# Layer 0 front layer-norm statistics for batches 1 to 3, moved from VectorE to ScalarE

A Trainium2 kernel in raw Bass, reviewed for correctness before it was run.

## The reference

~~~python
import numpy as np
import jax
import jax.numpy as jnp
def _softmax(x, axis=-1):
    return jax.nn.softmax(x, axis=axis)
def _gelu(x):
    return jax.nn.gelu(x, approximate=True)
def _silu(x):
    return jax.nn.silu(x)
def _sigmoid(x):
    return jax.nn.sigmoid(x)
def _layernorm(x, axis=-1, eps=1e-05):
    m = jnp.mean(x, axis=axis, keepdims=True)
    v = jnp.var(x, axis=axis, keepdims=True)
    return (x - m) / jnp.sqrt(v + eps)
def _scatter_add(tgt, idx, src, axis=0):
    return tgt.at[idx].add(src)
def _segment_sum(src, seg, n):
    return jax.ops.segment_sum(src, seg, n)
kernel_name = 'mk_sandwich_d2_jaxref_r8_1cc07a'
def setup_inputs(seed: int=0):
    np.random.seed(seed)
    _w = jnp.asarray
    def _L0_attn_setup():
        import jax, jax.numpy as jnp
        import numpy as np
        HIDDEN = 512
        NUM_HEADS = 32
        HEAD_DIM = HIDDEN // NUM_HEADS
        B, S = (2, 128)
        def _alibi_slopes(n):
            start = 2.0 ** (-2.0 ** (-(np.log2(n) - 3)))
            return np.array([start ** (i + 1) for i in range(n)], dtype=np.float32)
        key = jax.random.key(seed)
        k1, k2, k3, k4 = jax.random.split(key, 4)
        hidden_states = jax.random.normal(k1, (B, S, HIDDEN), jnp.float32)
        Wq = jax.random.normal(k2, (HIDDEN, HIDDEN), jnp.float32) * 0.02
        Wkv = jax.random.normal(k3, (HIDDEN, 2 * HEAD_DIM), jnp.float32) * 0.02
        Wo = jax.random.normal(k4, (HIDDEN, HIDDEN), jnp.float32) * 0.02
        return {'hidden_states': hidden_states, 'Wq': Wq, 'Wkv': Wkv, 'Wo': Wo}
    _L0_attn_in = _L0_attn_setup()
    def _L0_ffn_setup():
        import jax, jax.numpy as jnp
        import numpy as np
        BLOCK = 32
        def _dequantize(q_scales, q_vals):
            OUT, n_blocks = q_scales.shape
            codes = q_vals.astype(jnp.float32) - 128.0
            w = q_scales[:, :, None] * codes
            return w.reshape(OUT, n_blocks * BLOCK)
        key = jax.random.key(seed)
        k1, k2, k3, k4 = jax.random.split(key, 4)
        B, S, IN, OUT = (2, 512, 512, 512)
        n_blocks = IN // BLOCK
        x = jax.random.normal(k1, (B, S, IN), dtype=jnp.float32)
        q_scales = jax.random.uniform(k2, (OUT, n_blocks), dtype=jnp.float32) * 0.05
        q_vals = jax.random.randint(k3, (OUT, n_blocks, BLOCK), 0, 32, dtype=jnp.int32)
        bias = jax.random.normal(k4, (OUT,), dtype=jnp.float32)
        return {'x': x, 'q_scales': q_scales, 'q_vals': q_vals, 'bias': bias}
    _L0_ffn_in = _L0_ffn_setup()
    def _L1_attn_setup():
        import jax, jax.numpy as jnp
        import numpy as np
        HIDDEN = 512
        N_HEADS = 32
        KV_HEADS = 8
        HEAD_DIM = 128
        LOW_RANK = 64
        TOP_K_ROPE = 32
        ROPE_THETA = 10000.0
        B, S = (2, 256)
        GROUPS = N_HEADS // KV_HEADS
        _half = HEAD_DIM // 2
        _m = np.ones(_half, dtype=bool)
        _m[:TOP_K_ROPE] = False
        _m = np.concatenate([_m, _m])
        NOPE_MASK = np.tile(_m, KV_HEADS)
        ROPE_IDX = jnp.asarray(np.where(~NOPE_MASK)[0])
        NOPE_IDX = jnp.asarray(np.where(NOPE_MASK)[0])
        R_DIM = int((~NOPE_MASK).sum())
        C_DIM = LOW_RANK * KV_HEADS
        def _rope_tables(seq_len, dtype):
            inv_freq = 1.0 / ROPE_THETA ** (np.arange(0, HEAD_DIM, 2, dtype=np.float32) / HEAD_DIM)
            pos = np.arange(seq_len, dtype=np.float32)
            freqs = np.outer(pos, inv_freq)
            emb = np.concatenate([freqs, freqs], axis=-1)
            return (jnp.asarray(np.cos(emb), dtype), jnp.asarray(np.sin(emb), dtype))
        def _rotate_half(x):
            x1, x2 = (x[..., :HEAD_DIM // 2], x[..., HEAD_DIM // 2:])
            return jnp.concatenate([-x2, x1], axis=-1)
        key = jax.random.key(seed)
        ks = jax.random.split(key, 7)
        s = 0.02
        return {'hidden_states': jax.random.normal(ks[0], (B, S, HIDDEN), jnp.float32), 'Wq': jax.random.normal(ks[1], (N_HEADS * HEAD_DIM, HIDDEN), jnp.float32) * s, 'Wkr': jax.random.normal(ks[2], (R_DIM, HIDDEN), jnp.float32) * s, 'Wdk': jax.random.normal(ks[3], (C_DIM, HIDDEN), jnp.float32) * s, 'Wupk': jax.random.normal(ks[4], (KV_HEADS * HEAD_DIM - R_DIM, C_DIM), jnp.float32) * s, 'Wupv': jax.random.normal(ks[5], (KV_HEADS * HEAD_DIM, C_DIM), jnp.float32) * s, 'Wo': jax.random.normal(ks[6], (HIDDEN, N_HEADS * HEAD_DIM), jnp.float32) * s}
    _L1_attn_in = _L1_attn_setup()
    def _L1_ffn_setup():
        import jax, jax.numpy as jnp
        import numpy as np
        _TRIPLES = [(1, 2, 3), (1, 4, 5), (1, 7, 6), (2, 4, 6), (2, 5, 7), (3, 4, 7), (3, 6, 5)]
        def _oct_struct():
            S = np.zeros((8, 8, 8), np.float32)
            S[0, 0, 0] = 1.0
            for i in range(1, 8):
                S[0, i, i] = 1.0
                S[i, 0, i] = 1.0
                S[i, i, 0] = -1.0
            for a, b, c in _TRIPLES:
                for x, y, z in ((a, b, c), (b, c, a), (c, a, b)):
                    S[x, y, z] = 1.0
                    S[y, x, z] = -1.0
            return jnp.asarray(S)
        S_OCT = _oct_struct()
        N_EMBD = 512
        HIDDEN = 1366
        def ternary_dequant(W):
            scale = jnp.mean(jnp.abs(W))
            Wq = scale * jnp.clip(jnp.round(W / scale), -1.0, 1.0)
            return W + jax.lax.stop_gradient(Wq - W)
        def oct_ternary_linear(xp, W):
            Wq = ternary_dequant(W)
            M = jnp.einsum('jik,jod->koid', S_OCT, Wq)
            return jnp.einsum('...id,koid->...ko', xp, M)
        key = jax.random.key(seed)
        k1, k2, k3, k4 = jax.random.split(key, 4)
        B, T = (2, 256)
        d8, h8 = (N_EMBD // 8, HIDDEN // 8)
        std_in = 1.0 / np.sqrt(N_EMBD)
        std_h = 1.0 / np.sqrt(HIDDEN)
        return {'x': jax.random.normal(k1, (B, T, N_EMBD), jnp.float32), 'w_gate': jax.random.normal(k2, (8, h8, d8), jnp.float32) * std_in, 'w_up': jax.random.normal(k3, (8, h8, d8), jnp.float32) * std_in, 'w_down': jax.random.normal(k4, (8, d8, h8), jnp.float32) * std_h}
    _L1_ffn_in = _L1_ffn_setup()
    _d = {'L0_attn_hidden_states': _L0_attn_in['hidden_states'], 'L0_attn_Wq': _L0_attn_in['Wq'], 'L0_attn_Wkv': _L0_attn_in['Wkv'], 'L0_attn_Wo': _L0_attn_in['Wo'], 'L0_ffn_q_scales': _L0_ffn_in['q_scales'], 'L0_ffn_q_vals': _L0_ffn_in['q_vals'], 'L0_ffn_bias': _L0_ffn_in['bias'], 'L1_attn_Wq': _L1_attn_in['Wq'], 'L1_attn_Wkr': _L1_attn_in['Wkr'], 'L1_attn_Wdk': _L1_attn_in['Wdk'], 'L1_attn_Wupk': _L1_attn_in['Wupk'], 'L1_attn_Wupv': _L1_attn_in['Wupv'], 'L1_attn_Wo': _L1_attn_in['Wo'], 'L1_ffn_w_gate': _L1_ffn_in['w_gate'], 'L1_ffn_w_up': _L1_ffn_in['w_up'], 'L1_ffn_w_down': _L1_ffn_in['w_down']}
    _x0 = _d['L0_attn_hidden_states']
    _d['L0_attn_hidden_states'] = jax.random.normal(jax.random.fold_in(jax.random.key(seed), 1), (4, 512, 512), dtype=_x0.dtype)
    del _x0
    return _d
def reference(L0_attn_hidden_states, L0_attn_Wq, L0_attn_Wkv, L0_attn_Wo, L0_ffn_q_scales, L0_ffn_q_vals, L0_ffn_bias, L1_attn_Wq, L1_attn_Wkr, L1_attn_Wdk, L1_attn_Wupk, L1_attn_Wupv, L1_attn_Wo, L1_ffn_w_gate, L1_ffn_w_up, L1_ffn_w_down):
    def _L0_attn_ref(hidden_states, Wq, Wkv, Wo):
        import jax, jax.numpy as jnp
        import numpy as np
        HIDDEN = 512
        NUM_HEADS = 32
        HEAD_DIM = HIDDEN // NUM_HEADS
        B, S = (2, 128)
        def _alibi_slopes(n):
            start = 2.0 ** (-2.0 ** (-(np.log2(n) - 3)))
            return np.array([start ** (i + 1) for i in range(n)], dtype=np.float32)
        b, s, h = hidden_states.shape
        scale = HEAD_DIM ** (-0.5)
        q = (hidden_states @ Wq).reshape(b, s, NUM_HEADS, HEAD_DIM)
        kv = hidden_states @ Wkv
        k, v = (kv[..., :HEAD_DIM], kv[..., HEAD_DIM:])
        scores = jnp.einsum('bqhd,bkd->bhqk', q, k) * scale
        pos = jnp.arange(s)
        slopes = jnp.asarray(_alibi_slopes(NUM_HEADS))
        bias = slopes[:, None, None] * (pos[None, None, :] - pos[None, :, None]).astype(jnp.float32)
        causal = pos[None, :] <= pos[:, None]
        scores = jnp.where(causal[None, None], scores + bias[None], -jnp.inf)
        attn = jax.nn.softmax(scores, axis=-1)
        out = jnp.einsum('bhqk,bkd->bqhd', attn, v).reshape(b, s, h)
        return out @ Wo
    def _L0_ffn_ref(x, q_scales, q_vals, bias):
        import jax, jax.numpy as jnp
        import numpy as np
        BLOCK = 32
        def _dequantize(q_scales, q_vals):
            OUT, n_blocks = q_scales.shape
            codes = q_vals.astype(jnp.float32) - 128.0
            w = q_scales[:, :, None] * codes
            return w.reshape(OUT, n_blocks * BLOCK)
        W = _dequantize(q_scales, q_vals)
        out = jnp.einsum('bsi,oi->bso', x, W) + bias
        return out
    def _L1_attn_ref(hidden_states, Wq, Wkr, Wdk, Wupk, Wupv, Wo):
        import jax, jax.numpy as jnp
        import numpy as np
        HIDDEN = 512
        N_HEADS = 32
        KV_HEADS = 8
        HEAD_DIM = 128
        LOW_RANK = 64
        TOP_K_ROPE = 32
        ROPE_THETA = 10000.0
        B, S = (2, 256)
        GROUPS = N_HEADS // KV_HEADS
        _half = HEAD_DIM // 2
        _m = np.ones(_half, dtype=bool)
        _m[:TOP_K_ROPE] = False
        _m = np.concatenate([_m, _m])
        NOPE_MASK = np.tile(_m, KV_HEADS)
        ROPE_IDX = jnp.asarray(np.where(~NOPE_MASK)[0])
        NOPE_IDX = jnp.asarray(np.where(NOPE_MASK)[0])
        R_DIM = int((~NOPE_MASK).sum())
        C_DIM = LOW_RANK * KV_HEADS
        def _rope_tables(seq_len, dtype):
            inv_freq = 1.0 / ROPE_THETA ** (np.arange(0, HEAD_DIM, 2, dtype=np.float32) / HEAD_DIM)
            pos = np.arange(seq_len, dtype=np.float32)
            freqs = np.outer(pos, inv_freq)
            emb = np.concatenate([freqs, freqs], axis=-1)
            return (jnp.asarray(np.cos(emb), dtype), jnp.asarray(np.sin(emb), dtype))
        def _rotate_half(x):
            x1, x2 = (x[..., :HEAD_DIM // 2], x[..., HEAD_DIM // 2:])
            return jnp.concatenate([-x2, x1], axis=-1)
        bsz, q_len, _ = hidden_states.shape
        dt = hidden_states.dtype
        q = (hidden_states @ Wq.T).reshape(bsz, q_len, N_HEADS, HEAD_DIM).transpose(0, 2, 1, 3)
        k_r0 = hidden_states @ Wkr.T
        key_flat = jnp.zeros((bsz, q_len, KV_HEADS * HEAD_DIM), dt).at[..., ROPE_IDX].set(k_r0)
        k = key_flat.reshape(bsz, q_len, KV_HEADS, HEAD_DIM).transpose(0, 2, 1, 3)
        cos, sin = _rope_tables(q_len, dt)
        cos, sin = (cos[None, None], sin[None, None])
        q = q * cos + _rotate_half(q) * sin
        k = k * cos + _rotate_half(k) * sin
        k_r = k.transpose(0, 2, 1, 3).reshape(bsz, q_len, KV_HEADS * HEAD_DIM)[..., ROPE_IDX]
        c_kv = hidden_states @ Wdk.T
        k_c = c_kv @ Wupk.T
        v = (c_kv @ Wupv.T).reshape(bsz, q_len, KV_HEADS, HEAD_DIM).transpose(0, 2, 1, 3)
        key_full = jnp.zeros((bsz, q_len, KV_HEADS * HEAD_DIM), dt).at[..., NOPE_IDX].set(k_c).at[..., ROPE_IDX].set(k_r)
        k = key_full.reshape(bsz, q_len, KV_HEADS, HEAD_DIM).transpose(0, 2, 1, 3)
        k = jnp.repeat(k, GROUPS, axis=1)
        v = jnp.repeat(v, GROUPS, axis=1)
        scale = 1.0 / jnp.sqrt(jnp.asarray(HEAD_DIM, dt))
        scores = jnp.einsum('bhqd,bhkd->bhqk', q, k) * scale
        causal = jnp.tril(jnp.ones((q_len, q_len), bool))
        scores = jnp.where(causal[None, None], scores, jnp.asarray(-1000000000.0, dt))
        attn = jax.nn.softmax(scores, axis=-1)
        out = jnp.einsum('bhqk,bhkd->bhqd', attn, v)
        out = out.transpose(0, 2, 1, 3).reshape(bsz, q_len, N_HEADS * HEAD_DIM)
        return out @ Wo.T
    def _L1_ffn_ref(x, w_gate, w_up, w_down):
        import jax, jax.numpy as jnp
        import numpy as np
        _TRIPLES = [(1, 2, 3), (1, 4, 5), (1, 7, 6), (2, 4, 6), (2, 5, 7), (3, 4, 7), (3, 6, 5)]
        def _oct_struct():
            S = np.zeros((8, 8, 8), np.float32)
            S[0, 0, 0] = 1.0
            for i in range(1, 8):
                S[0, i, i] = 1.0
                S[i, 0, i] = 1.0
                S[i, i, 0] = -1.0
            for a, b, c in _TRIPLES:
                for x, y, z in ((a, b, c), (b, c, a), (c, a, b)):
                    S[x, y, z] = 1.0
                    S[y, x, z] = -1.0
            return jnp.asarray(S)
        S_OCT = _oct_struct()
        N_EMBD = 512
        HIDDEN = 1366
        def ternary_dequant(W):
            scale = jnp.mean(jnp.abs(W))
            Wq = scale * jnp.clip(jnp.round(W / scale), -1.0, 1.0)
            return W + jax.lax.stop_gradient(Wq - W)
        def oct_ternary_linear(xp, W):
            Wq = ternary_dequant(W)
            M = jnp.einsum('jik,jod->koid', S_OCT, Wq)
            return jnp.einsum('...id,koid->...ko', xp, M)
        B, T, D = x.shape
        xp = x.reshape(B, T, 8, D // 8)
        gate = oct_ternary_linear(xp, w_gate).reshape(B, T, -1)
        up = oct_ternary_linear(xp, w_up).reshape(B, T, -1)
        h = jax.nn.silu(gate) * up
        hp = h.reshape(B, T, 8, h.shape[-1] // 8)
        out = oct_ternary_linear(hp, w_down).reshape(B, T, D)
        return out
    x = L0_attn_hidden_states
    x = x + _layernorm(_L0_attn_ref(_layernorm(x, axis=-1), L0_attn_Wq, L0_attn_Wkv, L0_attn_Wo), axis=-1)
    x = x + _layernorm(_L0_ffn_ref(_layernorm(x, axis=-1), L0_ffn_q_scales, L0_ffn_q_vals, L0_ffn_bias), axis=-1)
    x = x + _layernorm(_L1_attn_ref(_layernorm(x, axis=-1), L1_attn_Wq, L1_attn_Wkr, L1_attn_Wdk, L1_attn_Wupk, L1_attn_Wupv, L1_attn_Wo), axis=-1)
    x = x + _layernorm(_L1_ffn_ref(_layernorm(x, axis=-1), L1_ffn_w_gate, L1_ffn_w_up, L1_ffn_w_down), axis=-1)
    return x
_drawn_inputs = setup_inputs
def setup_inputs(seed=0):
    import zlib
    import numpy as np
    out = dict(_drawn_inputs(seed))
    spreads = {}
    factors = {}
    for name, (base, spread) in spreads.items():
        noise = np.random.default_rng([zlib.crc32(name.encode()), seed]).standard_normal(out[name].shape)
        drawn = base * np.exp(spread * noise) if base else spread * noise
        out[name] = jnp.asarray(drawn.astype(out[name].dtype))
    for name, factor in factors.items():
        out[name] = (out[name] * factor).astype(out[name].dtype)
    return out
~~~

## The kernel before

This version passed the check below.

Parts that the change does not touch are left out, as marked.

~~~python
from contextlib import ExitStack
import concourse.bass as bass
import numpy as np
from concourse import mybir
ALU = mybir.AluOpType
ACT = mybir.ActivationFunctionType
AX = mybir.AxisListType
F32 = mybir.dt.float32
F16 = mybir.dt.float16
I32 = mybir.dt.int32
RMAX = bass.bass_isa.ReduceOp.max
RADD = bass.bass_isa.ReduceOp.add
P = 128
B, S, D = 4, 512, 512
KT = D // P
TT = S // P
EPS = 1e-5
MASKED = -1e20
TINY = 1e-30
FAR = 60000.0
MAXU = 4096.0
H0, E0 = 32, 16
PAIRS = H0 // 2
SLOPE0 = 2.0 ** (-(2.0 ** (-(np.log2(H0) - 3))))
SLOPES = [float(np.float32(SLOPE0 ** (i + 1))) for i in range(H0)]
EV = E0 + 1
KEYS = ((2, 3), (1,), (0,))
COLD = {2: 0, 3: 2, 1: 3, 0: 6}
H1, G1, E1 = 32, 8, 128
HG = H1 // G1
UP = 64 + E1
WK = E1 + E1
HID = 1360
HT = -(-HID // P)
OH, OD = HID // 8, D // 8
TRI = [P * t * (t + 1) // 2 for t in range(TT)]
TRIW = P * TT * (TT + 1) // 2
COL = [sum(TT - i for i in range(j)) for j in range(TT)]
NBLK = TT * (TT + 1) // 2
# ... lines 40 to 56 left out
class Scope:
    def __init__(self, nc, stack):
        self.nc, self.stack, self.sems = nc, stack, []
    def sb(self, name, shape, dt=F32):
        return self.stack.enter_context(self.nc.sbuf_tensor(name, shape, dt))
    def ps(self, name, shape, dt=F32):
        return self.stack.enter_context(self.nc.psum_tensor(name, shape, dt))
    def sem(self, name):
        s = self.stack.enter_context(self.nc.semaphore(name))
# ... lines 66 to 140 left out
def layer0(nc, A, W0, C, K0, N1, xT, x2_dram):
    with ExitStack() as stack:
        sc = Scope(nc, stack)
        NP = B * PAIRS
        NG = NP // 4
        GP = 4
        X_LAG, V_LAG, N_LAG = 6, 8, 9
        GQ, GKV, GO, GF = range(4)
# ... lines 149 to 170 left out
        ro = sc.sb("ro", [P, 3, 2, TT])
        mx = sc.sb("mx", [P, 2, P])
        mh = [sc.sb("m_hi", [32, 2, P], F16), sc.sb("m_lo", [32, 2, P], F16)]
        slh = sc.sb("slopes_hi", [P, H0], F16)
        col = sc.sb("slope_rows", [P, PAIRS])
        unit = sc.sb("unit", [P, 1])
        runit = sc.sb("runit", [P, 1])
        fq = sc.sb("fq", [P, 1])
        cy = sc.sb("cy", [P, 1])
        first_sum = sc.sb("first_sum", [P, TT])
        st = sc.sb("st", [P, 3, TT, 6])
        mv = sc.sb("mv", [P, TT, 2])
        ve = sc.sb("ve", [P, TT])
        rs = sc.sb("rs", [P, TT])
        nb = sc.sb("nb", [P, TT])
        tst = sc.sb("tail_st", [P, TT, 6])
        tmv = sc.sb("tail_mv", [P, TT, 2])
        tve = sc.sb("tail_ve", [P, TT])
        trs = sc.sb("tail_rs", [P, TT])
        tnb = sc.sb("tail_nb", [P, TT])
        xl, yl = xf, on
        banks = [sc.ps(f"bank{i}", [P, S]) for i in range(8)]
        s_dv = sc.sem("s_dve_steps")
        s_io = sc.sem("s_positions_and_slopes")
        s_sc = sc.sem("s_scalars")
        s_st = sc.sem("s_stacks_started")
        s_xf = sc.sem("s_front_loaded")
        s_xb = sc.sem("s_x_loaded")
        s_xl = sc.sem("s_last_x_loaded")
        s_ve = sc.sem("s_variance")
        s_pw = sc.sem("s_rstd")
        s_rs = sc.sem("s_rstd_and_shift")
        s_nm = sc.sem("s_rows_normed")
        s_ad = sc.sem("s_rows_added")
        s_tv = sc.sem("s_tail_variance")
        s_tw = sc.sem("s_tail_rstd")
        s_tr = sc.sem("s_tail_rstd_and_shift")
        s_tn = sc.sem("s_tail_normed")
        s_ta = sc.sem("s_tail_added")
        s_tf = sc.sem("s_t_filled")
        s_th = sc.sem("s_t_hi_out")
        s_tl = sc.sem("s_t_lo_out")
        s_kf = sc.sem("s_keys_filled")
        s_kh = sc.sem("s_keys_hi")
        s_kd = sc.sem("s_keys_out")
        s_kt = sc.sem("s_keys_hi_placed")
        s_kb = sc.sem("s_keys_both")
        s_kr = sc.sem("s_key_stacks_ready")
        s_vf = sc.sem("s_values_filled")
        s_vd = sc.sem("s_values_out")
        s_qf = sc.sem("s_queries_filled")
        s_qh = sc.sem("s_queries_hi")
# ... lines 223 to 233 left out
        s_wh = sc.sem("s_weights_hi")
        s_wl = sc.sem("s_weights_lo")
        s_wc = sc.sem("s_last_weights_lo")
        s_vh = sc.sem("s_values_hi")
        s_pf = sc.sem("s_pv_filled")
        s_pd = sc.sem("s_pv_out")
        s_ro = sc.sem("s_sum_reciprocals")
        s_on = sc.sem("s_heads_normed")
        s_yf = sc.sem("s_y_filled")
        s_yd = sc.sem("s_y_out")
        s_ff = sc.sem("s_f_filled")
        s_fd = sc.sem("s_f_out")
        s_out = sc.sem("s_x_stored")
        N1.prepare(sc)
        sc.sems.append(K0.s_stored)
        LAST = B - 1
        STEPS = range(-6, NP + 10)
        FRONT = {"load": -16, "n1": (-8, -7), "K": -3, "V": 0}
        BACK = {"load": 30, "o": (14, 18, 22, 25), "y": (26, 27, 28, 30), "n2": (36, 37), "f": (37, 38, 39, 40),
                "n3": (47, 48)}
        NORM = {"n1": -10, "a1": 30, "n2": 34, "a2": 40, "n3": 44}
        STATS = {"n1": (-13, -12, -11, -10), "n2": (33, 33, 34, 34), "n3": (43, 43, 44, 44)}
        def at(n, when):
            b, r = divmod(n - when, PAIRS)
            return b if r == 0 and 0 <= b < B else None
        def has(kind, b):
            return (b > 0 if kind == "n1" else b < LAST - 1 if kind in ("a2", "n3") else
                    b < LAST if kind in ("y", "f", "n2", "a1") else True)
        def offset(kind, b, t):
            late = {("f", LAST - 1, TT - 1): 41, ("o", LAST, TT - 1): 24}
            return late.get((kind, b, t), BACK[kind][t])
        def others(n):
            out = []
            g, r = divmod(n + 5, GP)
            if r == 0 and 0 <= g < NG:
                out.append(("q", g))
            if at(n, FRONT["K"]) is not None:
                out.append(("K", at(n, FRONT["K"])))
            for kind in ("y", "f"):
                out += [(kind, b, t) for t in range(TT) for b in range(B)
                        if n == PAIRS * b + offset(kind, b, t) and has(kind, b)]
            if at(n, FRONT["V"]) is not None:
                out.append(("V", at(n, FRONT["V"])))
# ... lines 277 to 295 left out
        L = LAST
        END = [("y", L, 0), ("y", L, 1), ("g1", L, 0), ("y", L, 2), ("y", L, 3), ("g2", L, 0), ("n2", L, 0), ("n2", L, 1),
# ... lines 298 to 344 left out
        with nc.Block() as block:
            @block.sync
            def _(sp):
# ... lines 348 to 365 left out
                def store_rows(b):
                    sp.wait_ge(s_ad, TT * (add_no["a2", b] + 1))
                    sp.dma_start(x2_dram[b].rearrange("(t p) d -> p t d", p=P), xb[:, :, :]).then_inc(s_out, 16)
                for n in STEPS:
                    b = at(n, FRONT["load"])
                    if b is not None and b > 0:
                        if b > 1:
                            sp.wait_ge(*last_of("n1", b - 1))
                        sp.dma_start(xf[:, :, :], A["x"][b].rearrange("(t p) d -> p t d", p=P)).then_inc(s_xf, 16)
                    b = at(n, BACK["load"])
                    if n == PAIRS * LAST - 4:
                        sp.wait_ge(*last_of("n1", LAST))
                        sp.dma_start(xl[:, :, :], A["x"][LAST].rearrange("(t p) d -> p t d", p=P)).then_inc(s_xl, 16)
                    if b is not None and b < LAST:
                        if b >= 1:
                            sp.wait_ge(s_out, 16 * b)
                            sp.wait_ge(s_nm, TT * (norm_no["n3", b - 1] + 1))
                        sp.dma_start(xb[:, :, :], A["x"][b].rearrange("(t p) d -> p t d", p=P)).then_inc(s_xb, 16)
                    g, r = divmod(n - 1, GP)
                    if r == 0 and 0 <= g - 1 < NG:
# ... lines 386 to 406 left out
            def _(pool):
# ... lines 408 to 412 left out
                def rstd(i):
                    pool.wait_ge(s_ve, i + 1)
                    if i >= 1:
                        pool.wait_ge(s_nm, TT * i)
                    pool.tensor_tensor(rs[:, :], ve[:, :], C["mhalf"][:, 0:TT], ALU.pow).then_inc(s_pw, 1)
                    pool.wait_ge(s_pw, 2 * i + 1)
                    pool.tensor_tensor(nb[:, :], mv[:, :, 0], rs[:, :], ALU.mult).then_inc(s_pw, 1)
                    pool.wait_ge(s_pw, 2 * i + 2)
                    pool.tensor_scalar(nb[:, :], nb[:, :], -1.0, None, ALU.mult).then_inc(s_rs, 1)
# ... lines 422 to 441 left out
                def add_rows(u, tiles):
# ... lines 443 to 445 left out
                    for t in tiles:
                        pool.wait_ge(s_nm, TT * norm_no[u] + t + 1)
                        y = ya if kind == "a1" else yb
                        pool.tensor_tensor(xb[:, t, :], xb[:, t, :], y[:, t, :], ALU.add).then_inc(s_ad, 1)
                def adds_at(n, tile):
                    for u in norms_at(n):
# ... lines 452 to 486 left out
            def _(pe):
# ... lines 488 to 506 left out
                PARTS = (((0, 3, 0),), ((1, 3, 0),), ((0, 0, 0), (0, 2, P)), ((1, 0, 0), (1, 2, P)),
                         ((0, 1, 0), (1, 1, 2 * P)))
                XPARTS = (((0, 0, 0),), ((1, 0, 0),), ((0, 1, 0), (0, 3, 3 * P)), ((1, 1, 0), (1, 3, 3 * P)),
# ... lines 510 to 563 left out
                HALVES = (range(KT // 2), range(KT // 2, KT))
                def ready_bank(u):
                    kind, b = u[0], u[1]
                    out = take(u)
                    if kind == "K" and b:
                        pe.wait_ge(*emptied[("n1", b, TT - 1)])
                    elif kind == "q" and b >= GP:
                        pe.wait_ge(*emptied[("n1", b // GP, TT - 1)])
                    elif kind == "y":
                        pe.wait_ge(*emptied[("o", b, TT - 1)])
                    elif kind == "f":
                        pe.wait_ge(*emptied[("n2", b, u[2])])
                    return out
                def half(u, i):
# ... lines 578 to 592 left out
                def fill(u):
# ... lines 594 to 597 left out
                    elif kind == "V":
                        out = take(u)
                        if b:
                            pe.wait_ge(*emptied[("n1", b, TT - 1)])
                        for t in range(TT):
                            ins = product(out[:, t * E0:(t + 1) * E0],
# ... lines 604 to 651 left out
            def _(act):
# ... lines 653 to 660 left out
                def hi4(u):
# ... lines 662 to 669 left out
                    act.activation(transposed(u, 0), bank_of(u)[:, :].rearrange("p (k c) -> p k c", c=P),
                                   ACT.Copy).then_inc(s_th, 1)
                def evacuate(u):
                    kind, b = u[0], u[1]
                    if kind in ("n1", "o", "n2", "n3"):
                        hi4(u)
                    elif kind == "K":
                        act.wait_ge(*filled[u])
                        if b >= 1:
                            act.wait_ge(s_kr, 4 * b)
                        act.activation(kk[0][:, :], bank_of(u)[:, :], ACT.Copy).then_inc(s_kh, 1)
                    elif kind == "V":
                        act.wait_ge(*filled[u])
                        if b >= 2:
                            act.wait_ge(*filled[("pv", PAIRS * (b - 1) - 1)])
                        act.activation(v2[:, b % 2, :, 0:E0],
                                       bank_of(u)[:, 0:TT * E0].rearrange("p (t e) -> p t e", e=E0),
                                       ACT.Copy).then_inc(s_vh, 1)
                    elif kind == "q":
                        g = u[1]
                        act.wait_ge(*filled[u])
                        if g >= 2:
                            act.wait_ge(s_qs[g % 2], 16 * 6 * (g // 2))
                        act.activation(qq[0][:, g % 2, :], bank_of(u)[:, :], ACT.Copy,
                                       scale=fq[:, 0:1]).then_inc(s_qh, 1)
                    elif kind == "y":
                        act.wait_ge(*filled[u])
                        if u[2] == 0 and b >= 1:
                            act.wait_ge(*last_of("n2", b - 1))
                        act.activation(ya[:, u[2], :], bank_of(u)[:, :], ACT.Copy,
                                       scale=cy[:, 0:1]).then_inc(s_yd, 1)
                def normalise(u, t):
                    kind, b = u
                    src = {"n1": xf, "a1": ya, "a2": yb, "n2": xb, "n3": xb}[kind]
                    dst = {"n1": xf, "a1": ya, "n2": ya, "a2": yb, "n3": yb}[kind]
                    act.wait_ge(s_rs, norm_no[u] + 1)
                    if kind in ("n2", "n3"):
                        act.wait_ge(s_ad, TT * (add_no["a" + str(int(kind[1]) - 1), b] + 1))
                    act.activation(dst[:, t, :], src[:, t, :], ACT.Identity, scale=rs[:, t:t + 1],
                                   bias=nb[:, t:t + 1]).then_inc(s_nm, 1)
                def exponential(p, i):
                    if p >= 2 and i in (0, 2, 4):
                        act.wait_ge(*((s_wl, 2 * (p - 2) + 1), (s_wl, 2 * (p - 2) + 2), (s_wc, p - 1))[i // 2])
                    if (p, i) == (0, 0):
                        act.wait_ge(K0.s_stored, K0.STORED)
                    act.wait_ge(*filled[("x", p, i)])
                    act.activation(px[:, p % 2, i, :], bank_of(("x", p, i))[:, :], ACT.Exp,
                                   scale=unit[:, 0:1]).then_inc(s_ed, 1)
                def copy_heads(p):
                    act.wait_ge(*filled[("pv", p)])
                    if p >= 3:
                        act.wait_ge(s_on, p - 2)
                    act.activation(ob[:, p % 3, :, :, :].rearrange("p h t e -> p (h t e)"),
                                   bank_of(("pv", p))[:, 0:2 * TT * EV], ACT.Copy).then_inc(s_pd, 1)
                def maxima_hi(g):
                    act.wait_ge(*filled[("m", g)])
                    if g >= 2:
                        act.wait_ge(s_mr[g % 2], 16 * 4 * (g // 2))
                    act.activation(mh[0][:, g % 2, :], bank_of(("m", g))[0:32, 0:P], ACT.Copy,
                                   scale=-1.0 / MAXU).then_inc(s_mh, 1)
                def stack_keys(b, i, e):
                    k, half = (kz, ks)[i], ("even", "odd")[e]
                    act.wait_ge(*((s_kd, b + 1), (s_kb, b + 1))[i])
                    if b >= 2:
                        act.wait_ge(*filled[("x", PAIRS * (b - 1) - 1, 4)])
                    act.activation(k[:, b % 2, e, :], kb[:, i, :], ACT.Copy,
                                   scale=row[half][:, 0:1]).then_inc(s_kr, 1)
                for n in STEPS:
                    extra = others(n)
                    for i in range(5):
                        if 0 <= n - X_LAG < NP:
                            exponential(n - X_LAG, i)
                        if i == 2 and 0 <= n - V_LAG < NP:
                            copy_heads(n - V_LAG)
                        if i == 3:
                            for u in extra[:1]:
                                evacuate(u)
                        if i == 3 and n % GP == 0 and 0 <= n // GP - 1 < NG:
                            maxima_hi(n // GP - 1)
                        if i == 4:
                            for u in extra[1:]:
                                evacuate(u)
                        for u in norms_at(n - 2) if i != 2 else ():
                            normalise(u, i if i < 2 else i - 1)
                        if i > 2 and at(n, FRONT["K"] + 1) is not None:
                            stack_keys(at(n, FRONT["K"] + 1), 0, i - 3)
                        if i < 2 and at(n, FRONT["K"] + 2) is not None:
                            stack_keys(at(n, FRONT["K"] + 2), 1, i)
                    if -1 <= n < GP - 2:
                        start_stack(n + 2)
                def tail_rows(k, t):
                    src, dst = ((ya, ya), (xl, ya), (yl, yl), (xl, yl))[k]
                    act.wait_ge(s_tr, tail_no[k, t])
                    if k % 2:
                        act.wait_ge(s_ta, TT * (k // 2) + t + 1)
                    act.activation(dst[:, t, :], src[:, t, :], ACT.Identity, scale=trs[:, t:t + 1],
                                   bias=tnb[:, t:t + 1]).then_inc(s_tn, 1)
                ahead = LAST - 1
                evacuate(("y", LAST, 0))
                for t in range(3):
                    normalise(("a2", ahead), t)
                evacuate(("y", LAST, 1))
                tail_rows(0, 0)
                evacuate(("y", LAST, 2))
# ... lines 774 to 809 left out
            def _(dve):
# ... lines 811 to 814 left out
                def scalars():
# ... lines 816 to 820 left out
                    tiny(dve.tensor_scalar(slq[:, 0, :], sl[:, :], runit[:, 0:1], None, ALU.mult))
                    tiny(dve.tensor_copy(slh[:, :], slq[:, 0, :]))
                    tiny(dve.tensor_copy(slq[:, 1, :], slh[:, :]))
                    tiny(dve.tensor_tensor(slq[:, 0, :], slq[:, 0, :], slq[:, 1, :], ALU.subtract))
                    heads = slq[:, :, :].rearrange("p l (i e) -> p l i e", e=2)
                    for i, (l, e, r) in enumerate(((1, 0, 0), (0, 0, 2), (1, 1, 64), (0, 1, 66))):
                        if i == 0:
                            tiny(dve.tensor_scalar(col[:, :], heads[:, l, :, e], C["ident"][:, r:r + 1], None, ALU.mult))
                        else:
                            tiny(dve.scalar_tensor_tensor(col[:, :], heads[:, l, :, e], C["ident"][:, r:r + 1],
                                                          col[:, :], ALU.mult, ALU.add))
                    dve.nop().then_inc(s_st, 1)
                    ch.tick(dve.tensor_scalar(cy[:, :], gm[:, GKV:GKV + 1], gm[:, GO:GO + 1], None, ALU.mult))
                    tiny(dve.tensor_scalar(fq[:, :], fq[:, :], runit[:, 0:1], None, ALU.mult))
                    dve.nop().then_inc(s_sc, 1)
                    dve.wait_ge(s_io, 1)
                def statistics(t, src):
                    ch.tick(dve.bn_stats(st[:, 1 if src is xf else 2 if src is ya else 0, t, :], src[:, t, :]))
                def variance(u):
                    if norm_no[u]:
                        dve.wait_ge(s_nm, TT * norm_no[u])
                    ch.settle()
                    for t in range(TT):
                        ch.tick(dve.bn_aggr(mv[:, t, :], st[:, {"n1": 1, "a1": 2}.get(u[0], 0), t, :]))
                    ch.settle()
                    dve.tensor_scalar(ve[:, :], mv[:, :, 1], EPS, None, ALU.add).then_inc(s_ve, 1)
                def lo4(u):
                    dve.wait_ge(s_th, filled[u][1])
                    dve.tensor_tensor(transposed(u, 1), bank_of(u)[:, :].rearrange("p (k c) -> p k c", c=P),
                                      transposed(u, 0), ALU.subtract).then_inc(s_tl, 1)
                def join_keys(u):
                    b = u[1]
                    if b >= 1:
                        dve.wait_ge(s_kr, 4 * b)
                    dve.wait_ge(s_kh, b + 1)
                    dve.scalar_tensor_tensor(kk[1][:, :], kk[0][:, :], row["place"][:, 0:1], posr[:, :],
                                             ALU.mult, ALU.add).then_inc(s_kt, 1)
                    dve.wait_ge(s_kt, b + 1)
                    dve.scalar_tensor_tensor(kb[:, 0, :], bank_of(u)[:, :], row["lo"][:, 0:1], kk[1][:, :],
                                             ALU.mult, ALU.add).then_inc(s_kd, 1)
                def add_key_maxima(b):
                    dve.wait_ge(s_kd, b + 1)
                    dve.tensor_scalar(kb[:, 1, :], kb[:, 0, :], row["max"][:, 0:1], None, ALU.add).then_inc(s_kb, 1)
                def evacuate(u):
                    kind, b = u[0], u[1]
# ... lines 866 to 881 left out
                    elif kind == "f":
# ... lines 883 to 885 left out
                        dve.scalar_tensor_tensor(yb[:, u[2], :], bank_of(u)[:, :], gm[:, GF:GF + 1],
                                                 C["bias"][:, :], ALU.mult, ALU.add).then_inc(s_fd, 1)
                        dve.wait_ge(*emptied[u])
                        statistics(u[2], yb)
# ... lines 890 to 907 left out
                    c = slice(2 * i, 2 * i + 2)
                    dve.wait_ge(s_wh, 3 * p + i + 1)
                    if p >= 2:
                        dve.wait_ge(s_pf, p - 1)
                    dve.tensor_tensor(ph[1][:, p % 2, c, :], px[:, p % 2, c, :], ph[0][:, p % 2, c, :],
                                      ALU.subtract).then_inc(s_wl, 1)
                def join_maxima(g):
                    dve.wait_ge(*emptied[("s", GP * g + 3, 4)])
                    m4 = mx[:, g % 2, :].rearrange("p (o h t) -> p h t o", o=4, t=TT)
                    dve.tensor_reduce(m4[:, :, 2, 0], m4[:, :, 0, 1:4], AX.X, ALU.max).then_inc(s_mx, 1)
                def maxima_lo(g):
                    dve.wait_ge(s_mh, g + 1)
                    dve.scalar_tensor_tensor(mh[1][:, g % 2, :], bank_of(("m", g))[0:32, 0:P], -1.0 / MAXU,
                                             mh[0][:, g % 2, :], ALU.mult, ALU.subtract).then_inc(s_md, 1)
                def sum_reciprocals(p):
                    dve.wait_ge(*emptied[("pv", p)])
                    if p >= 3:
                        dve.wait_ge(s_on, p - 2)
                    dve.reciprocal(ro[:, p % 3, :, :], ob[:, p % 3, :, :, E0]).then_inc(s_ro, 1)
                def some_statistics(tiles):
                    for kind, b, t in tiles:
                        if kind == "n1":
                            dve.wait_ge(s_xf, 16 * b)
                            statistics(t, xf)
                        else:
                            dve.wait_ge(s_ad, TT * add_no["a" + str(int(kind[1]) - 1), b] + t + 1)
                            statistics(t, xb)
                scalars()
                for n in STEPS:
                    extra = others(n)
                    if n % GP == 0 and 0 <= n // GP - 1 < NG:
                        join_maxima(n // GP - 1)
                    if 0 <= n - X_LAG - 1 < NP:
                        weights_lo(n - X_LAG - 1, 0)
                    if 0 <= n < NP:
                        maximise(n, (0, 1))
                    if 0 <= n - X_LAG - 1 < NP:
                        weights_lo(n - X_LAG - 1, 1)
                    if 0 <= n < NP:
                        maximise(n, (2, 3))
                    if n >= NP and n - V_LAG < NP:
                        sum_reciprocals(n - V_LAG)
                    for u in extra[:1]:
                        evacuate(u)
                    if at(n, FRONT["K"] + 1) is not None:
                        add_key_maxima(at(n, FRONT["K"] + 1))
                    some_statistics(stats_at(n)[:1])
                    if 0 <= n < NP:
# ... lines 956 to 965 left out
                def tail_statistics(k, t, rows):
# ... lines 967 to 969 left out
                    ch.settle()
                    dve.tensor_scalar(tve[:, t:t + 1], tmv[:, t, 1:2], EPS, None, ALU.add).then_inc(s_tv, 1)
                def tail_y(t):
                    dve.wait_ge(*emptied["y", LAST, t])
                    tail_statistics(0, t, ya)
                def tail_f(t):
                    u = ("f", LAST, t)
                    dve.wait_ge(*filled[u])
                    dve.scalar_tensor_tensor(yl[:, t, :], bank_of(u)[:, :], gm[:, GF:GF + 1], C["bias"][:, :],
                                             ALU.mult, ALU.add).then_inc(s_fd, 1)
                    dve.wait_ge(*emptied[u])
                    tail_statistics(2, t, yl)
                def tail_add(k, t):
                    dve.wait_ge(s_tn, tail_no[k, t])
                    if k == 0 and t == 0:
                        dve.wait_ge(s_xl, 16)
                    dve.tensor_tensor(xl[:, t, :], xl[:, t, :], (ya, yl)[k // 2][:, t, :], ALU.add).then_inc(s_ta, 1)
                    dve.wait_ge(s_ta, TT * (k // 2) + t + 1)
                    tail_statistics(k + 1, t, xl)
# ... lines 989 to 1031 left out
class FirstRows:
# ... lines 1033 to 1065 left out
    def load(self, sp):
        sp.dma_start(self.xf[:, :, :], self.A["x"][0].rearrange("(t p) d -> p t d", p=P)).then_inc(self.s_x, 16)
        sp.dma_start(self.C["ident"][:, :], self.A["ident"]).then_inc(self.s_c, 16)
        sp.dma_start(self.rel[:, :], self.A["rel"]).then_inc(self.s_c, 16)
    def on_pool(self, pool):
# ... lines 1071 to 1074 left out
        pool.wait_ge(self.s_pw, 1)
        pool.wait_ge(self.s_ve, 1)
        pool.tensor_tensor(self.rs[:, :], self.ve[:, :], self.C["mhalf"][:, 0:TT], ALU.pow).then_inc(self.s_pw, 1)
        pool.wait_ge(self.s_pw, 2)
        pool.tensor_tensor(self.nb[:, :], self.mv[:, :, 0], self.rs[:, :], ALU.mult).then_inc(self.s_pw, 1)
        pool.wait_ge(self.s_pw, 3)
        pool.tensor_scalar(self.nb[:, :], self.nb[:, :], -1.0, None, ALU.mult).then_inc(self.s_rs, 1)
    def statistics(self, dve):
        ch = self.ch = Chain(dve, self.s_dv)
        dve.wait_ge(self.s_x, 16)
# ... lines 1085 to 1089 left out
        ch.settle()
        dve.tensor_scalar(self.ve[:, :], self.mv[:, :, 1], EPS, None, ALU.add).then_inc(self.s_ve, 1)
    def normalise(self, act):
        act.wait_ge(self.s_rs, 1)
        for t in range(TT):
            act.activation(self.xf[:, t, :], self.xf[:, t, :], ACT.Identity, scale=self.rs[:, t:t + 1],
                           bias=self.nb[:, t:t + 1]).then_inc(self.s_nm, 1)
    def transpose(self, pe, banks):
        pe.wait_ge(self.s_c, 32)
# ... lines 1099 to 1105 left out
    def high(self, act, banks):
        for t in range(TT):
            act.wait_ge(self.s_tf, t + 1)
            act.activation(self.aT[0][:, :, t * P:(t + 1) * P], banks[t][:, :].rearrange("p (k c) -> p k c", c=P),
                           ACT.Copy).then_inc(self.s_hi, 1)
    def low(self, dve, banks):
        for t in range(TT):
# ... lines 1113 to 1143 left out
class FusedUpProjections:
# ... lines 1145 to 1179 left out
    def copy(self, act, which):
        for i in which:
            act.wait_ge(self.s_f, i + 1)
            act.activation(self.fused[:, i, :], self.bank_of(i)[:, :], ACT.Copy).then_inc(self.s_e, 1)
    def store(self, sp):
        for i, (m, n) in enumerate(self.tiles):
            sp.wait_ge(self.s_e, i + 1)
            sp.dma_start(self.dram[m * P:(m + 1) * P, n * S:(n + 1) * S], self.fused[:, i, :]).then_inc(self.s_o, 16)
class SecondStart:
# ... lines 1189 to 1267 left out
    def high(self, act, i):
        raw, w = self.jobs[i]
        act.wait_ge(self.s_rg, 1)
        act.activation(self.flat(w[0]), self.flat(raw), ACT.Copy, scale=self.rg[:, i:i + 1]).then_inc(self.s_hi, 1)
    def low(self, dve, i):
        raw, w = self.jobs[i]
# ... lines 1274 to 1277 left out
class FeedForwardStart:
# ... lines 1279 to 1321 left out
    def on_sync(self, sp, i, free):
# ... lines 1323 to 1332 left out
        if i == 15:
            sp.wait_ge(self.s_cp, 2)
            sp.dma_start(self.xb[:, :, :], self.x2[0].rearrange("(t p) d -> p t d", p=P)).then_inc(self.s_x, 16)
    def on_pool(self, pool, i):
        if i == 9:
# ... lines 1338 to 1341 left out
        if i in (16, 20):
            n = (16, 20).index(i)
            pool.wait_ge(self.s_ve, n + 1)
            pool.tensor_tensor(self.rs, self.ve, self.C["mhalf"][:, 0:TT], ALU.pow).then_inc(self.s_rs, 1)
        if i in (17, 18):
            pool.wait_ge(self.s_x, 16)
            for t in (2 * i - 34, 2 * i - 33):
                pool.wait_ge(self.s_nd, t + 1)
                pool.tensor_tensor(self.row(t), self.xb[:, t, :], self.nb[:, t, :], ALU.add).then_inc(self.s_ad, 1)
    def on_vector(self, dve, i):
        if self.ch is None:
            self.ch = Chain(dve, self.s_dv)
        ch, scale = self.ch, self.scale
        GATE, UPW, DOWN = range(3)
        def abs_sum(k, loads):
            dve.wait_ge(self.s_ld[k], 16 * loads)
            dve.tensor_reduce(self.am[:, k:k + 1], self.raw[k], AX.X, ALU.add,
                              apply_absolute_value=True).then_inc(self.s_am, 1)
        def statistics(t, added):
            if added:
                dve.wait_ge(self.s_ad, t + 1)
            ch.tick(dve.bn_stats(self.st[:, t, :], self.row(t)))
            if t < TT - 1:
# ... lines 1365 to 1368 left out
            ch.settle()
            dve.tensor_scalar(self.ve, self.mv[:, :, 1], EPS, None, ALU.add).then_inc(self.s_ve, 1)
        def normalise(n, tiles, done):
            dve.wait_ge(self.s_rs, n)
# ... lines 1373 to 1425 left out
    def high(self, act, t, bank):
        act.wait_ge(self.s_tf, t + 1)
        act.activation(self.xT[0][:, :, t * P:(t + 1) * P], bank[:, :].rearrange("p (k c) -> p k c", c=P),
                       ACT.Copy).then_inc(self.s_th, 1)
    def low(self, dve, t, bank):
        dve.wait_ge(self.s_th, t + 1)
        dve.tensor_tensor(self.xT[1][:, :, t * P:(t + 1) * P], bank[:, :].rearrange("p (k c) -> p k c", c=P),
                          self.xT[0][:, :, t * P:(t + 1) * P], ALU.subtract).then_inc(self.s_tl, 1)
def attention1(nc, A, C, F, N1, xT, yacc, x2_dram):
    with ExitStack() as stack:
        sc = Scope(nc, stack)
        NB = B * G1
        NH = NB * HG
        PG = B * HG
        PV_LAG = 5
        WO_LAG = PV_LAG + 4
# ... lines 1442 to 1463 left out
        GKV, GQ, GO = range(3)
# ... lines 1465 to 1497 left out
        TILES = ((0, 1), (2,), (3,))
        STEPS = range(NH + WO_LAG + 1)
# ... lines 1500 to 1568 left out
        with nc.Block() as block:
# ... lines 1570 to 1602 left out
            def _(pool):
                for n in STEPS:
                    for u in roped(n):
# ... lines 1606 to 1616 left out
                        pool.tensor_tensor(qf[:, i % 2, :], qs[:, i % 2, :], t2[:, i % 2, :],
                                           ALU.add).then_inc(s_qf, 1)
                    for m in maxima.get(n, []):
                        pool.wait_ge(s_am, max_no[m] + 1)
# ... lines 1621 to 1701 left out
            def _(act):
# ... lines 1703 to 1710 left out
                def roped_hi(u):
# ... lines 1712 to 1717 left out
                    else:
                        if u[1] >= 3:
                            act.wait_ge(s_sf, 3 * (u[1] - 2))
                        dst = qT[0][:, u[1] % 3, :]
                    act.activation(dst, qf[:, i % 2, :], ACT.Copy).then_inc(s_qh, 1)
                def copy_product(u):
                    i = rope_no[u]
# ... lines 1725 to 1728 left out
                    act.activation(qs[0:64, i % 2, :], q[64:128, :], ACT.Copy)
                    act.activation(qs[64:128, i % 2, :], q[0:64, :], ACT.Copy).then_inc(s_qc, 1)
                def values_hi(u):
                    act.wait_ge(s_rf, proj_no[u] + 1)
                    if u[1] >= 2:
                        act.wait_ge(s_of, HG * (u[1] - 1))
                    act.activation(flat(v[0][:, u[1] % 2, :, :]), bank_of(u)[:, :], ACT.Copy).then_inc(s_vh, 1)
                def exponentials(m):
                    for t in range(TT):
# ... lines 1738 to 1742 left out
                def outputs_hi(m):
# ... lines 1744 to 1747 left out
                    act.activation(oT[0][:, bg % 2, :, h, :], bank_of(("pv", m))[:, :].rearrange(
                        "p (t c) -> p t c", c=P), ACT.Copy).then_inc(s_oh, 1)
                def weights_hi(p):
                    kind, g, h = p
# ... lines 1752 to 1758 left out
                    else:
                        act.wait_ge(s_rf, proj_no[kind, B * g - 1] + 1)
                    act.activation(hi, raw, ACT.Copy, scale=rg[:, i:i + 1]).then_inc(s_wh, 1)
                for n in STEPS:
                    if 0 <= n - 3 < NH:
# ... lines 1764 to 1780 left out
            def _(dve):
# ... lines 1782 to 1819 left out
                def add_projection(w):
# ... lines 1821 to 1826 left out
                    else:
                        dve.scalar_tensor_tensor(y, bank_of(("wo", w))[:, :], scale, y, ALU.mult,
                                                 ALU.add).then_inc(s_yd, 1)
                def sum_reciprocal(m):
                    dve.wait_ge(s_ex, m + 1)
# ... lines 1832 to 1896 left out
def feed_forward1(nc, A, C, F, xT, yacc, x2_dram, out):
    with ExitStack() as stack:
# ... lines 1899 to 1920 left out
        GATE, UPW, DOWN = range(3)
        full = (HT - 1) * P
        LAST = B - 1
# ... lines 1924 to 1952 left out
        ACT_UNITS = (4, 5, 6, 7)
        POOL_UNITS = (2, 3)
        DVE_UNITS = (0, 1)
# ... lines 1956 to 1972 left out
        with nc.Block() as block:
            @block.sync
            def _(sp):
                def load_x(b):
                    sp.dma_start(xb[:, :, :], x2_dram[b].rearrange("(t p) d -> p t d", p=P)).then_inc(s_x, 16)
                for k in range(HT - 1):
                    sp.dma_start(raw_down[:, k, :], A["w_down"][k * P:(k + 1) * P, :]).then_inc(s_dl, 16)
# ... lines 1980 to 2240 left out
def build(nc, A, out, stages=4):
    x2_dram = nc.dram_tensor("x2_scratch", [B, S, D], F32).ap()
    fused_dram = nc.dram_tensor("fused_scratch", [D, G1 * UP], F32).ap()
    with ExitStack() as stack:
        sc = Scope(nc, stack)
        C = {"ident": sc.sb("ident", [P, P]), "mhalf": sc.sb("mhalf", [P, 8])}
# ... lines 2247 to 2307 left out
        F = FeedForwardStart(sc, A, C, N1.raw_kv)
# ... lines 2309 to 2349 left out
def lay_out(inputs):
# ... lines 2351 to 2355 left out
    out = {
        "x": a["L0_attn_hidden_states"],
        "wq0": a["L0_attn_Wq"],
        "wk0": np.tile(wkv[:, :E0], (1, P // E0)),
# ... lines 2360 to 2377 left out
def declare(nc, arrays):
    return {n: nc.dram_tensor(f"in_{n}", v.shape, mybir.dt.from_np(v.dtype), kind="ExternalInput").ap()
            for n, v in arrays.items()}
def kernel(**inputs):
# ... lines 2382 to 2385 left out
    A = declare(nc, arrays)
    out = nc.dram_tensor("out_x", [B, S, D], F32, kind="ExternalOutput").ap()
# ... lines 2388 to 2391 left out
~~~

## The change

The row statistics for the first layer norm of batches 1 to 3 move off VectorE, which ran `bn_stats` and `bn_aggr` on `xf`. ScalarE now sums each row tile with an Identity activation and `accum_out`, scales the sums to means, and takes centred sums of squares with a Square activation. VectorE only copies the mean into `mv[:, :, 0]` and forms `ve` as the sum of squares over `D` plus `EPS`. The reciprocal root on GpSimd and the normalisation on ScalarE stay as they were.

~~~diff
--- before.py
+++ after.py
@@ -188,8 +188,12 @@
         tve = sc.sb("tail_ve", [P, TT])
         trs = sc.sb("tail_rs", [P, TT])
         tnb = sc.sb("tail_nb", [P, TT])
         xl, yl = xf, on
+        squares = sc.sb("squares", [P, D], F16)
+        fsum = sc.sb("front_sum", [P, TT])
+        fmean = sc.sb("front_mean", [P, TT])
+        fsq = sc.sb("front_squares", [P, TT])
         banks = [sc.ps(f"bank{i}", [P, S]) for i in range(8)]
         s_dv = sc.sem("s_dve_steps")
         s_io = sc.sem("s_positions_and_slopes")
         s_sc = sc.sem("s_scalars")
@@ -197,8 +201,11 @@
         s_xf = sc.sem("s_front_loaded")
         s_xb = sc.sem("s_x_loaded")
         s_xl = sc.sem("s_last_x_loaded")
         s_ve = sc.sem("s_variance")
+        s_fs = sc.sem("s_front_summed")
+        s_fm = sc.sem("s_front_mean")
+        s_fq = sc.sem("s_front_squared")
         s_pw = sc.sem("s_rstd")
         s_rs = sc.sem("s_rstd_and_shift")
         s_nm = sc.sem("s_rows_normed")
         s_ad = sc.sem("s_rows_added")
@@ -251,9 +258,10 @@
         FRONT = {"load": -16, "n1": (-8, -7), "K": -3, "V": 0}
         BACK = {"load": 30, "o": (14, 18, 22, 25), "y": (26, 27, 28, 30), "n2": (36, 37), "f": (37, 38, 39, 40),
                 "n3": (47, 48)}
         NORM = {"n1": -10, "a1": 30, "n2": 34, "a2": 40, "n3": 44}
-        STATS = {"n1": (-13, -12, -11, -10), "n2": (33, 33, 34, 34), "n3": (43, 43, 44, 44)}
+        FSUM, FSQ = -14, -12
+        STATS = {"n2": (33, 33, 34, 34), "n3": (43, 43, 44, 44)}
         def at(n, when):
             b, r = divmod(n - when, PAIRS)
             return b if r == 0 and 0 <= b < B else None
         def has(kind, b):
@@ -706,8 +714,19 @@
                     if kind in ("n2", "n3"):
                         act.wait_ge(s_ad, TT * (add_no["a" + str(int(kind[1]) - 1), b] + 1))
                     act.activation(dst[:, t, :], src[:, t, :], ACT.Identity, scale=rs[:, t:t + 1],
                                    bias=nb[:, t:t + 1]).then_inc(s_nm, 1)
+                def sum_front(b, t):
+                    act.wait_ge(s_xf, 16 * b)
+                    act.activation(squares[:, :], xf[:, t, :], ACT.Identity, scale=1.0, bias=0.0,
+                                   accum_out=fsum[:, t:t + 1]).then_inc(s_fs, 1)
+                def square_front(b, t):
+                    if t == 0:
+                        act.wait_ge(s_fs, TT * b)
+                        act.activation(fmean[:, :], fsum[:, :], ACT.Copy, scale=1.0 / D).then_inc(s_fm, 1)
+                        act.wait_ge(s_fm, b)
+                    act.activation(squares[:, :], xf[:, t, :], ACT.Square, scale=-1.0, bias=fmean[:, t:t + 1],
+                                   accum_out=fsq[:, t:t + 1]).then_inc(s_fq, 1)
                 def exponential(p, i):
                     if p >= 2 and i in (0, 2, 4):
                         act.wait_ge(*((s_wl, 2 * (p - 2) + 1), (s_wl, 2 * (p - 2) + 2), (s_wc, p - 1))[i // 2])
                     if (p, i) == (0, 0):
@@ -748,8 +767,11 @@
                             maxima_hi(n // GP - 1)
                         if i == 4:
                             for u in extra[1:]:
                                 evacuate(u)
+                        for k, work in ((FSUM, sum_front), (FSQ, square_front)):
+                            if i != 2 and at(n, k) is not None and at(n, k) > 0:
+                                work(at(n, k), i if i < 2 else i - 1)
                         for u in norms_at(n - 2) if i != 2 else ():
                             normalise(u, i if i < 2 else i - 1)
                         if i > 2 and at(n, FRONT["K"] + 1) is not None:
                             stack_keys(at(n, FRONT["K"] + 1), 0, i - 3)
@@ -838,8 +860,13 @@
                     ch.tick(dve.bn_stats(st[:, 1 if src is xf else 2 if src is ya else 0, t, :], src[:, t, :]))
                 def variance(u):
                     if norm_no[u]:
                         dve.wait_ge(s_nm, TT * norm_no[u])
+                    if u[0] == "n1":
+                        dve.wait_ge(s_fq, TT * u[1])
+                        dve.tensor_copy(mv[:, :, 0], fmean[:, :])
+                        dve.tensor_scalar(ve[:, :], fsq[:, :], 1.0 / D, EPS, ALU.mult, ALU.add).then_inc(s_ve, 1)
+                        return
                     ch.settle()
                     for t in range(TT):
                         ch.tick(dve.bn_aggr(mv[:, t, :], st[:, {"n1": 1, "a1": 2}.get(u[0], 0), t, :]))
                     ch.settle()
@@ -925,14 +952,10 @@
                         dve.wait_ge(s_on, p - 2)
                     dve.reciprocal(ro[:, p % 3, :, :], ob[:, p % 3, :, :, E0]).then_inc(s_ro, 1)
                 def some_statistics(tiles):
                     for kind, b, t in tiles:
-                        if kind == "n1":
-                            dve.wait_ge(s_xf, 16 * b)
-                            statistics(t, xf)
-                        else:
-                            dve.wait_ge(s_ad, TT * add_no["a" + str(int(kind[1]) - 1), b] + t + 1)
-                            statistics(t, xb)
+                        dve.wait_ge(s_ad, TT * add_no["a" + str(int(kind[1]) - 1), b] + t + 1)
+                        statistics(t, xb)
                 scalars()
                 for n in STEPS:
                     extra = others(n)
                     if n % GP == 0 and 0 <= n // GP - 1 < NG:
~~~

## The check

The check is the build for the chip, then a run in the instruction-level simulator with its race detector on. The run must end, and the outputs must be finite and agree with the reference within bounds. The ways it can end:

A. it passes
B. a data race: two accesses to the same memory (SBUF, PSUM or DRAM) that nothing orders, a PSUM bank conflict among them
C. a semaphore race: a wait that different increments can meet, or an increment or clear that is not ordered with a wait and can change what the wait sees
D. deadlock or hang: instructions wait on each other for ever, whether the build finds the cycle, the simulator stops, or the run times out
E. NaN or inf turns up in an output or on the way
F. wrong values: finite, but they differ from the reference by more than the check allows
G. a read of memory that was never written or still holds another tile's data, or an access out of bounds
H. the build refuses the kernel: no space, an operand or instruction that the hardware rules do not allow, or a check of the builder such as low-precision accumulation
I. the chip stops the program with an error

## The review, before the run

**Trips and counts.** `at(n, FSUM)` with `b > 0` holds at n = 2, 18 and 34. `at(n, FSQ)` holds at n = 4, 20 and 36. All lie inside `STEPS`, which runs from -6 to 73. With `i != 2`, i = 0, 1, 3, 4 gives t = 0, 1, 2, 3.
- `s_fs` reaches 4, 8, 12 against `act.wait_ge(s_fs, TT * b)`.
- `s_fm` reaches 1, 2, 3 against `act.wait_ge(s_fm, b)`.
- `s_fq` reaches 4, 8, 12 against `dve.wait_ge(s_fq, TT * u[1])`.

Each new semaphore is incremented by ScalarE alone, so no foreign increment can satisfy a wait.

**xf.** The load for batch b is issued at step 16b-16, and ScalarE now waits `s_xf >= 16 * b` at step 16b-14. The next load waits for `last_of("n1", b - 1)`. That lies behind the in-place normalise, which itself lies behind `s_rs`, `s_ve` and `s_fq`. Reads, overwrite and reload are therefore ordered.

**fsum, fmean, fsq.** The same-engine read of `fsum` is guarded by `s_fs`, and the read of `fmean` as a bias pointer by `s_fm`. VectorE reads `fmean` and `fsq` after `s_fq`. ScalarE rewrites `fmean` for the next batch at step 16b+4. By then it has passed the `s_rs` wait of `normalise(("n1", b), ...)` at step 16b-8, which follows VectorE's reads through GpSimd.

**mv and ve.** `dve.tensor_copy(mv[:, :, 0], fmean[:, :])` carries no increment. The next VectorE instruction increments `s_ve`, and GpSimd waits on that. In-order completion covers the copy. The passing version already relies on this pattern on ScalarE, where two `qs` copies share one `s_qc` increment. Earlier readers of `mv` and `ve` are behind the `s_nm` wait. For `("n1", 1)`, the first norm unit, there is no earlier reader.

**Dropped settle.** The early return skips `ch.settle()`. Nothing in that branch reads a ticked result, and later branches settle for themselves.

**squares.** This deserves the least trust. Twenty-four ScalarE instructions write the whole tile, nobody reads it, and no semaphore separates a batch's four sums from each other, or its four squares from each other. ScalarE is strict FIFO, so the last write wins and the contents do not matter. Only a detector that flags same-engine write after write would object. PE accumulation into one bank depends on the same kind of program order.

**Deadlock.** VectorE at step 16b-10 waits for ScalarE step 16b-12. ScalarE there needs VectorE's `s_wl` from step 16b-13 and variances from step 16b-14 or earlier, so there is no cycle. ScalarE at 16b-14 needs the SP load at 16b-16. For b > 1 that load waits for the previous batch's transposes, at steps 16b-24 and 16b-23. The visible SP wait on `n3` at step 46 comes after the last front load at step 32.

**Numerics.** Square computes `(mean - x)^2`, and `ve = fsq / 512 + 1e-5` is the biased variance that `jnp.var` uses. The sign of `nb` is unchanged. The Trainium skill's page on ScalarE activation tables says the accumulator adds fp32 results, so the F16 dump does not round the sums. Inputs are standard normal, so values and squares stay far below the F16 maximum.

**Build.** `bias=0.0` on Identity is a plain number; the existing Exp call in `exponential` passes no bias and builds. A float scale with a pointer bias is a legal combination. `tensor_scalar` takes two immediates in the order used elsewhere. The new buffers cost 1 KiB plus 48 bytes per partition. The total in use is not visible, and aliases such as `xl, yl = xf, on` hint at care over space. `stats_at` is not shown; it must iterate over what `STATS` holds, now without `"n1"`.

**Uninitialised reads.** All four columns of `fsum`, `fmean` and `fsq` are written before use, provided `accum_out` overwrites its target.

Chances: A 74%, B 9%, C 1%, D 3%, E 1%, F 3%, G 2%, H 6%, I 1%.
Forecast: A

## The result

The version failed with a data race.

~~~text
RaceCondition: Single-core race (core 0)
WRITE(squares) without proper synchronization with prior op WRITE(squares) which is Activation instruction #56, but this WRITE is only synchronized with Activation instructions through #39.
Prior Instruction I-9864 : ACT Activation wait:S[s_front_loaded]>=16 out=[dt.float16@squares_set:[[512, 128], [1, 512]], dt.float32@front_sum_set:[[4, 128], [1, 1]]] in=[dt.float32@x_front_set:[[2048, 128], [1, 512]], 0, 1, 0] func=ActivationFunctionType.Identity  update:S[s_front_summed]++1
Current Instruction I-9866 : ACT Activation wait:S[s_front_loaded]>=16 out=[dt.float16@squares_set:[[512, 128], [1, 512]], dt.float32@front_sum_set+1:[[4, 128], [1, 1]]] in=[dt.float32@x_front_set+512:[[2048, 128], [1, 512]], 0, 1, 0] func=ActivationFunctionType.Identity  update:S[s_front_summed]++1
~~~

## The repair

A later version passed the same check. Against the failing version:

~~~diff
--- before.py
+++ after.py
@@ -711,25 +711,29 @@
                     src = {"n1": xf, "a1": ya, "a2": yb, "n2": xb, "n3": xb}[kind]
                     dst = {"n1": xf, "a1": ya, "n2": ya, "a2": yb, "n3": yb}[kind]
                     act.wait_ge(s_rs, norm_no[u] + 1)
                     if kind in ("n2", "n3"):
                         act.wait_ge(s_ad, TT * (add_no["a" + str(int(kind[1]) - 1), b] + 1))
                     act.activation(dst[:, t, :], src[:, t, :], ACT.Identity, scale=rs[:, t:t + 1],
                                    bias=nb[:, t:t + 1]).then_inc(s_nm, 1)
                 def sum_front(b, t):
                     act.wait_ge(s_xf, 16 * b)
+                    if b > 1 or t > 0:
+                        act.wait_ge(*(s_fs, TT * (b - 1) + t) if t else (s_fq, TT * (b - 1)))
                     act.activation(squares[:, :], xf[:, t, :], ACT.Identity, scale=1.0, bias=0.0,
                                    accum_out=fsum[:, t:t + 1]).then_inc(s_fs, 1)
                 def square_front(b, t):
                     if t == 0:
                         act.wait_ge(s_fs, TT * b)
                         act.activation(fmean[:, :], fsum[:, :], ACT.Copy, scale=1.0 / D).then_inc(s_fm, 1)
                         act.wait_ge(s_fm, b)
+                    else:
+                        act.wait_ge(s_fq, TT * (b - 1) + t)
                     act.activation(squares[:, :], xf[:, t, :], ACT.Square, scale=-1.0, bias=fmean[:, t:t + 1],
                                    accum_out=fsq[:, t:t + 1]).then_inc(s_fq, 1)
                 def exponential(p, i):
                     if p >= 2 and i in (0, 2, 4):
                         act.wait_ge(*((s_wl, 2 * (p - 2) + 1), (s_wl, 2 * (p - 2) + 2), (s_wc, p - 1))[i // 2])
                     if (p, i) == (0, 0):
                         act.wait_ge(K0.s_stored, K0.STORED)
                     act.wait_ge(*filled[("x", p, i)])
                     act.activation(px[:, p % 2, i, :], bank_of(("x", p, i))[:, :], ACT.Exp,
~~~

## Which parts matter

Each of these was run through the same check:

- only the part of the repair at lines 720 to 720 (from `act.activation(squares[:, :], xf[:, t, :], ACT.Identity, scale=1.0, bi`) of the failing version: failed with a data race, as before
- only the part of the repair at lines 727 to 727 (from `act.activation(squares[:, :], xf[:, t, :], ACT.Square, scale=-1.0, bia`) of the failing version: failed with a data race, as before

## Why

**The fault.** `squares` is one tile, `sc.sb("squares", [P, D], F16)`. Every call of `sum_front` and every call of `square_front` writes the whole of it. It is only a dump for an instruction whose wanted result is `accum_out`, and no line of the change reads it. The writes still share one address range, and the check wants them ordered by a semaphore even though one engine issues them all.

**How the message comes about.** Both instructions wait for `s_front_loaded` at 16, which is `16 * b` for b = 1, so the step is n = 2. The prior one accumulates into `front_sum_set` and reads `x_front_set` from offset 0, so it is t = 0. The current one accumulates into `front_sum_set+1` and reads from offset 512, so it is t = 1. They are the calls at i = 0 and i = 1.

Between the t = 0 write and the t = 1 write at n = 2, ScalarE waits only on `s_xf`, which SP's load raises. That says nothing about the t = 0 write having finished. The t = 0 write does raise `s_fs`, but ScalarE first waits on `s_fs` in `square_front`, at n = 4. The tool therefore finds the current write ordered only after ScalarE instructions through #39, while the prior write is #56.

**How far it reaches.** There are 24 writes: four sums and four squares for each of three batches.
- Within each group of four, three neighbouring pairs have no wait in the change that covers the earlier write. That is 18 pairs, nine among the sums and nine among the squares.
- From the last sum to the first square, `act.wait_ge(s_fs, TT * b)` already orders the two.
- From the last square of a batch to the next batch's first sum, an indirect order appears to exist: `s_fq` to VectorE, `s_ve` to GpSimd, `s_rs` back to ScalarE in `normalise`.

**The repair.** In `sum_front`, for t > 0, the new wait is on `s_fs` at `TT * (b - 1) + t`, the count reached when the preceding sum is done. For t = 0 and b > 1 it is on `s_fq` at `TT * (b - 1)`, the previous batch's last square. In `square_front` the new `else` waits on `s_fq` at `TT * (b - 1) + t`. With the old wait at t = 0, each write after the first waits for its predecessor.

The part runs decide that both places are needed. The `sum_front` part alone still failed with a data race, and so did the `square_front` part alone. This agrees with the nine pairs in each that the change leaves without such a wait.

The repair adds real order between the writes. Since no line of the change reads `squares`, that order should change no value; it appears to meet the check's rule rather than to correct a result.

**What had nothing to do with it.** The `mv` copy with no increment, the early return past `ch.settle()`, the means and the variance arithmetic all stand unchanged in the version that passed.

**Not settled.** The part runs do not show which pair was reported. Whether the branch for t = 0 and b > 1 is needed was not run apart; the indirect order above suggests it may not be. What put the bound at #39 cannot be read from the message.

## On a chip

Probably only the checker objects: the lines of the change show no reader of `squares`, and each sum goes to its own column of `fsum` or `fsq`, so the order of the dump writes cannot reach a result. This rests on the code and on the Trainium skill's PSUM page, which calls ScalarE's queue strict FIFO; no run on a chip is shown.

## The review in hindsight

The review found the right place and named the cause, then chose A and gave B 9%. The passage whose risk was weighed too low reads: "ScalarE is strict FIFO, so the last write wins and the contents do not matter. Only a detector that flags same-engine write after write would object."

It named the condition under which the version fails, but the forecast bet, without checking, that the detector takes program order on one engine as order. Its support, "PE accumulation into one bank", concerns another engine and instructions meant to add into the same place. The two `qs` copies under one `s_qc` increment, which the review cited for the `mv` copy, were a fair precedent there; they concern a later waiter on a later increment, and say nothing of two writes to the same place with no wait.

The code pointed the other way. GpSimd's `rstd` waits on its own `s_pw` between its own instructions, and `join_keys` makes VectorE wait on its own `s_kt`. The change itself has ScalarE wait on its own `s_fs` and `s_fm`. Those cases are reads after writes, so they do not prove the rule for two writes. They do show that program order is not relied on for those reads. Listing the waits between t = 0 and t = 1 of `sum_front` at n = 2 would have found only `s_xf`, raised by SP.

The counts, the reuse of `xf`, `fmean` and `fsq`, the `mv` copy and the numerics were sound, as the repaired version leaves them alone and passes.

## What to carry to other kernels

A dump tile that exists only because an instruction must have an output is still a buffer to the race detector. When a change reuses such a tile, list every pair of neighbouring writes and find the wait that orders each one, even when one engine issues both. An increment on the earlier write does not by itself order the later one; look for a wait before the later write, direct or through other engines, that covers the earlier one. When several loops share the tile, check every loop: here a wait in one of the two was not enough.
